# A change to a kernel

A Trainium2 kernel in raw Bass. Each change is traced through the code before it is run; then its result is given, and at the end why.

## The inputs

From the reference program:

~~~python
kernel_name = 'mk_flamingo_gated_d2_seqx_r2_7758e7'
~~~

The reference program's inputs, by name, type and shape:

~~~text
x: float32 [2, 2048, 512]
ctx_1024: float32 [2, 154, 512]
mask_BxS2_ik0: int32 [2, 154]
g_xattn: float32 [2]
g_ffn: float32 [2]
L0_xattn_Wq: float32 [512, 512]
L0_xattn_bq: float32 [512]
L0_xattn_Wk: float32 [512, 512]
L0_xattn_bk: float32 [512]
L0_xattn_Wv: float32 [512, 512]
L0_xattn_bv: float32 [512]
L0_xattn_Wo: float32 [512, 512]
L0_xattn_bo: float32 [512]
L0_ffn_W: float32 [8, 512, 512]
L0_ffn_b: float32 [8, 512]
L0_ffn_logits: float32 [8]
L0_ffn_u: float32 [8]
L1_xattn_Wq: float32 [512, 512]
L1_xattn_bq: float32 [512]
L1_xattn_Wk: float32 [512, 512]
L1_xattn_bk: float32 [512]
L1_xattn_Wv: float32 [512, 512]
L1_xattn_bv: float32 [512]
L1_xattn_Wo: float32 [512, 512]
L1_xattn_bo: float32 [512]
L1_ffn_w1: float32 [2048, 512]
L1_ffn_b1: float32 [2048]
L1_ffn_w2: float32 [512, 2048]
L1_ffn_b2: float32 [512]
~~~

## The kernel

This version passes the check below. Parts that the changes do not touch are left out, as marked.

~~~python
from contextlib import ExitStack
import numpy as np
import concourse.bass as bass
from concourse import mybir
FP32 = mybir.dt.float32
FP32R = mybir.dt.float32r
BF16 = mybir.dt.bfloat16
I32 = mybir.dt.int32
U32 = mybir.dt.uint32
ALU = mybir.AluOpType
ACT = mybir.ActivationFunctionType
AX = mybir.AxisListType
P = 128
B, S, D = 2, 2048, 512
KEYS = 154
HEADS = 16
HD = D // HEADS
# ... lines 18 to 20 left out
CH = D // P
HPG = P // HD
TOK = 512
SUB = TOK // P
TILES = B * S // P
STEPS_B = S // TOK
STEPS = B * STEPS_B
# ... lines 28 to 40 left out
WINDOW = {1: [("Q", 2)], 2: [("Q", 3)], 3: [("PV", 3)], 4: [("WO", 0)], 5: [("WO", 1)], 6: [("WO", 2)],
          7: [("WO", 3), ("PV", 0)], 8: [("XT", 0)], 9: [("XT", 1)], 10: [("XT", 2)], 11: [("XT", 3), ("PV", 1)],
          13: [("Q", 0)], 14: [("Q", 1)], 15: [("PV", 2)]}
DRAIN = {16: [("Q", 2)], 17: [("Q", 3)], 19: [("PV", 3)], 20: [("WO", 0)], 21: [("WO", 1)], 22: [("WO", 2)],
         23: [("WO", 3)]}
OF_BEFORE = (("Q", 2), ("Q", 3), ("PV", 3), ("WO", 0), ("WO", 1), ("WO", 2), ("WO", 3))
OF_NEXT = (("XT", 0), ("XT", 1), ("XT", 2), ("XT", 3), ("Q", 0), ("Q", 1))
def select(table, leave_out):
    events, uses, his = {}, 0, 0
    for k in sorted(table):
        events[k] = []
        for kind, i in table[k]:
            if (kind, i) not in leave_out:
                events[k].append((kind, i, uses, his))
                uses, his = uses + 1, his + (kind != "WO")
# ... lines 56 to 70 stand in the diff
PROLOGUE = 2 * CH
FULL_USES, FULL_HIS = EVENTS["full"][1:]
DENSE = [("OUT", 0), ("XT", 0), ("XT", 1), ("OUT", 1), ("XT", 2), ("XT", 3), ("OUT", 2), ("OUT", 3)]
DENSE_USES = len(DENSE)
def flat(ap):
    return ap.rearrange("p a n -> p (a n)")
def attention_layers(nc, x, ctxT, mask, gates, cols, rows, weights, W0, logits, u, X, ident, final):
    ctx = ExitStack()
    with ctx:
        def sb(name, shape, dt):
            return ctx.enter_context(nc.sbuf_tensor(name, shape, dt))
        def sem(name):
            return ctx.enter_context(nc.semaphore(name))
        wa_hi = sb("wa_hi", [P, CH, D], FP32R)
        wa_lo = sb("wa_lo", [P, CH, D], FP32R)
# ... lines 86 to 91 left out
        xt_hi = sb("xt_hi", [P, CH, TOK], FP32R)
        xt_lo = sb("xt_lo", [P, CH, TOK], FP32R)
# ... lines 94 to 97 left out
        xn = sb("xn", [P, SUB, D], FP32)
# ... lines 99 to 105 left out
        mask_add = sb("mask_add", [P, B, KEYS], FP32)
# ... lines 107 to 122 left out
        gum = sb("gum", [1, 8, OPS], FP32)
        gmax = sb("gmax", [1, OPS], FP32)
        gidx = sb("gidx", [1, OPS], U32)
        ps = ctx.enter_context(nc.psum_tensor("ps", [P, 8, 512], FP32))
        consts = sem("consts")
        zeroed = sem("zeroed")
        k_lo_zero = sem("k_lo_zero")
        small_in = sem("small_in")
        x_in0 = sem("x_in0")
        x_in1 = sem("x_in1")
        x_in2 = sem("x_in2")
        first_qo_in = sem("first_qo_in")
        raw_in = sem("raw_in")
        brow_in = sem("brow_in")
        prep = sem("prep")
        act_prep = sem("act_prep")
        bo_scaled = sem("bo_scaled")
        choice_max = sem("choice_max")
        pick = sem("pick")
        split_hi = sem("split_hi")
        split_lo = sem("split_lo")
        stats_done = sem("stats_done")
        aggr_done = sem("aggr_done")
        f_stats_done = sem("f_stats_done")
        f_aggr_done = sem("f_aggr_done")
        f_eps_done = sem("f_eps_done")
# ... lines 149 to 153 left out
        a_free = sem("a_free")
# ... lines 155 to 168 left out
        raw_a = pT[:, 0:CH, :]
# ... lines 170 to 173 left out
        ctx_t = scf[:, 0:CH * KEYS].rearrange("p (c k) -> p c k", c=CH)
        k_tmp = scf[:, CH * KEYS:2 * CH * KEYS].rearrange("p (c k) -> p c k", c=CH)
        mask_i = scf[:, CH * KEYS:(CH + B) * KEYS].bitcast(I32).rearrange("p (b k) -> p b k", b=B)
        mask_f = scf[:, (CH + B) * KEYS:(CH + 2 * B) * KEYS].rearrange("p (b k) -> p b k", b=B)
        def work(a):
            return ps[:, a % 2, :]
        def dense_bank(n):
            return ps[:, n % 4, :]
        def score_bank(v):
            return ps[:, 2 + v % 4, 0:HALF]
# ... lines 184 to 189 stand in the diff
            nonlocal uses, his
            at[name] = (uses, his)
            uses, his = uses + part_uses, his + part_his
        for l in range(LAYERS):
            part(("kv", l, 0), KV_USES, KV_HIS)
            if l:
                part("dense end", 2 * DENSE_USES - CH, CH)
            part(("prologue", l), PROLOGUE, PROLOGUE)
            part(("first", l, 0), *EVENTS["first"][1:])
            part(("full", l, 0), (STEPS_B - 1) * FULL_USES, (STEPS_B - 1) * FULL_HIS)
            part(("drain", l, 0), *EVENTS["drain"][1:])
# ... lines 201 to 210 stand in the diff
        LN_DENSE = STEPS
        def layer_program(eng, l, kv, prologue, units):
            def one(kind, b, step):
                a, h = at[kind, l, b]
                units(l, b, step, a, h, kind, a)
            def full(b, step, count):
                a, h = at["full", l, b]
                with eng.Fori(0, count) as it:
                    units(l, b, it + step, it * FULL_USES + a, it * FULL_HIS + h, "full", a)
            if l == 0:
                kv(l, 0)
            prologue(l)
            one("first", 0, 0)
            full(0, 1, STEPS_B - 1)
            one("drain", 0, STEPS_B - 1)
# ... lines 226 to 232 stand in the diff
            draining = kind in ("drain", "end")
            ks = range(UNITS, max(DRAIN) + 2) if draining else range(UNITS)
            carried = kind != "first"
            def events_of(k):
                if k == ks[0] - 1:
                    return CARRIED[kind]
                return events.get(k, [])
            return ks, draining, carried, events_of
        def load_biases(queue, l):
            for k in range(3):
                queue.dma_start(bias_cols[:, 3 * l + k, :], cols[l][k]).then_inc(small_in, 16)
        @block.sync
        def _(sp):
            def load_raw(dst, src):
                sp.dma_start(dst, src.rearrange("(c p) n -> p c n", p=P)).then_inc(raw_in, 16)
            def load_kv(l, b):
                load_raw(ctx_t, ctxT[:, b * KEYS:(b + 1) * KEYS])
                load_raw(raw_a, weights[l][1])
                load_raw(raw_b, weights[l][2])
            def load_qo(l):
                sp.wait_ge(a_free, at["kv", l, 0][0] + KV_USES)
                load_raw(raw_a, weights[l][0])
                load_raw(raw_b, weights[l][3])
            def after_values(l, b):
                kind = "end" if b else "drain"
                return at[kind, l, b][0] + EVENTS[kind][0][max(DRAIN) - SUB][0][2] + 1
            xv = x.rearrange("(t p) n -> p t n", p=P)
            def load_x(a, b, arrived):
                sp.dma_start(X[:, a:b, :], xv[:, a:b, :]).then_inc(arrived, 16)
            load_raw(ctx_t, ctxT[:, 0:KEYS])
            load_biases(sp, 0)
            load_raw(raw_a, weights[0][1])
            load_x(0, SUB, x_in0)
            load_raw(raw_b, weights[0][2])
            for k in range(2):
                sp.dma_start(first_qo[k], weights[0][3 * k].rearrange("(c p) n -> p c n", p=P)).then_inc(first_qo_in, 16)
            load_x(SUB, TAIL, x_in1)
            sp.dma_start(bo_row[:, :], rows[0].partition_broadcast(P)).then_inc(brow_in, 16)
            sp.wait_ge(split_lo, 2)
            load_x(TAIL, TILES, x_in2)
# ... lines 273 to 284 stand in the diff
            sp.dma_start(bo_row[:, :], rows[1].partition_broadcast(P)).then_inc(brow_in, 16)
            sp.wait_ge(a_free, after_values(1, 0))
            load_kv(1, 1)
        @block.gpsimd
        def _(pool):
            pool.sem_inc(pn_done, CREDIT)
            pool.memset(k_lo[:, :, :].bitcast(FP32), 0.0).then_inc(k_lo_zero, 1)
            pool.memset(ident[:, :], 0.0).then_inc(consts, 1)
            pool.memset(neg_half[:, :], -0.5).then_inc(consts, 1)
            pool.memset(eps_row[:, :], LN_EPS).then_inc(consts, 1)
# ... lines 295 to 299 left out
            def rstd_of(ln):
                pool.wait_ge(aggr_done, (ln + 1) * SUB)
                pool.tensor_tensor(vareps[:, :], vareps[:, :], meanvar[:, :, 1], ALU.add).then_inc(eps_done, 1)
                pool.wait_ge(eps_done, ln + 1)
                pool.tensor_tensor(rstd[:, :], vareps[:, :], neg_half[:, :], ALU.pow).then_inc(rstd_done, 1)
            def pre_add(ln, n, s):
                if s == 0:
                    pool.wait_ge(xn_ready, (ln + 1) * SUB)
# ... lines 308 to 315 left out
            def prologue(l):
                rstd_of(LN[l])
                pool.wait_ge(bo_scaled, 2 * l + 1)
                for s in range(SUB):
                    pre_add(LN[l], 0, s)
            def final_rstd(of):
                pool.wait_ge(f_aggr_done, of)
                pool.tensor_tensor(f_vareps[:, :], final["meanvar"][:, bass.ds(of * SUB - SUB, SUB), 1], eps_row[:, :],
                                   ALU.add).then_inc(f_eps_done, 1)
                pool.wait_ge(f_eps_done, of)
                pool.tensor_tensor(final["rstd"][:, bass.ds(of * SUB - SUB, SUB)], f_vareps[:, :], neg_half[:, :], ALU.pow)
            def units(l, b, step, a, h, kind, a_static):
                ks, draining, carried, _ = schedule(kind)
                if draining:
                    if (l, kind) == (1, "end"):
                        final_rstd(STEPS)
                    return
                unit0 = (step + l * STEPS) * UNITS
                for k in ks:
                    if k == SUB and kind != "last":
                        rstd_of(step + (LN[l] + 1))
# ... lines 337 to 346 stand in the diff
            rstd_of(LN_DENSE + 1)
            for s in range(SUB):
                pre_add(LN_DENSE + 1, SUB, s)
            with pool.Fori(0, STEPS - 2) as it:
                rstd_of(it + (LN_DENSE + 2))
                for s in range(SUB):
                    pre_add(it + (LN_DENSE + 2), (it + 2) * SUB, s)
            layer_program(pool, 1, lambda l, b: None, prologue, units)
        @block.scalar
        def _(act):
# ... lines 357 to 378 left out
            def upper_of_weights(arrived, n, pairs):
                act.wait_ge(arrived, n)
                for dst, src in pairs:
                    act.activation(dst, src, ACT.Copy).then_inc(split_hi, 1)
            def upper(use, bank, dst, bias=None):
                act.wait_ge(a_full, use + 1)
                if bias is None:
                    act.activation(dst, bank, ACT.Copy).then_inc(hi_done, 1)
                else:
                    act.activation(dst, bank, ACT.Identity, bias=bias).then_inc(hi_done, 1)
            def exps(l, unit0, k, carried):
                free = k + 1 - PR_BUFS
                act.wait_ge(t_full, unit0 + ((free if carried else max(free, 0)) + CREDIT))
                for h in range(HPG):
# ... lines 393 to 396 left out
                    else:
                        if h % 2 == 0:
                            act.wait_ge(max_done, unit0 * 2 + (2 * k + h // 2 + 1 - STEPS * UNITS))
# ... lines 400 to 413 left out
            def event(l, kind, i, bank, use):
                if kind == "XT":
                    upper(use, bank, xt_hi[:, i, :])
                elif kind == "Q":
                    upper(use, bank, q_hi[:, i, :], bias_cols[:, 3 * l, i:i + 1])
                elif kind == "PV":
                    upper(use, bank, ot_hi[:, i, :], bias_cols[:, 3 * l + 2, i:i + 1])
            def kv(l, b):
                if (l, b) == (0, 1):
                    choice()
                a0, _ = at["kv", l, b]
                for g in range(CH):
                    act.wait_ge(a_full, a0 + g + 1)
                    act.activation(k_tmp[:, g, :], work(a0 + g)[:, 0:KEYS], ACT.Identity, scale=SCALE,
                                   bias=bk_scaled[:, l, g:g + 1]).then_inc(k_tmp_done, 1)
                    act.wait_ge(k_tmp_done, (l * B + b) * CH + g + 1)
                    for h in range(HPG):
                        q = slice(h * HD, (h + 1) * HD)
                        i = act.activation(k_hi[q, g, h * KEYS:(h + 1) * KEYS], k_tmp[q, g, :], ACT.Copy)
                    i.then_inc(hi_done, 1)
            def prologue(l):
                if l:
                    act.wait_ge(a_full, at["prologue", l][0])
                raw_q, raw_o = (raw_a, raw_b) if l else first_qo
                arrived = (raw_in, 192) if l else (first_qo_in, 32)
                upper_of_weights(*arrived, ((wa_hi[:, :, :], raw_q),))
                a0, _ = at["prologue", l]
                for i in range(PROLOGUE):
                    event(l, "XT" if i < CH else "Q", i % CH, work(a0 + i), a0 + i)
                    if i == CH:
                        upper_of_weights(*arrived, ((wo_hi[:, :, :], raw_o),))
            def units(l, b, step, a, h, kind, a_static):
                unit0 = (step + l * STEPS) * UNITS
                ks, draining, carried, events_of = schedule(kind)
                for k in ks:
                    for name, i, use, _ in events_of(k - 1):
                        event(l, name, i, work(a_static + use), a + use)
                    if not draining:
# ... lines 452 to 467 stand in the diff
                    dense_step(it * (2 * DENSE_USES) + (a0 + j * DENSE_USES), j, True)
            kv(1, 0)
            dense_step(at["dense end"][0], 0, True)
            layer_program(act, 1, kv, prologue, units)
        @block.vector
        def _(dve):
            dve.sem_inc(s_free, CREDIT)
            dve.memset(k_hi[:, :, :].bitcast(FP32), 0.0).then_inc(zeroed, 1)
            dve.memset(v_rem[:, :, :], 0.0).then_inc(prep, 1)
            dve.wait_ge(small_in, 160)
# ... lines 478 to 502 left out
            def lower_of_weights(arrived, n, done, pairs):
                dve.wait_ge(arrived, n)
                for j, (dst, src, hi) in enumerate(pairs):
                    dve.wait_ge(split_hi, done + j + 1)
                    dve.tensor_tensor(dst, src, hi.bitcast(FP32), ALU.subtract).then_inc(split_lo, 1)
# ... lines 508 to 510 left out
            def aggregates(ln):
                dve.wait_ge(stats_done, (ln + 1) * SUB)
# ... lines 513 to 515 left out
            def normalised(ln, n, which):
                for s in which:
                    if s == 0:
                        dve.wait_ge(rstd_done, ln + 1)
                    dve.tensor_scalar(xn[:, s, :], tile_of(n + s), meanvar[:, s, 0:1], rstd[:, s:s + 1],
                                      ALU.subtract, ALU.mult).then_inc(xn_ready, 1)
            def layer_norm(ln, n):
                statistics(n, range(SUB))
                aggregates(ln)
                normalised(ln, n, range(SUB))
            def lower(hi_count, bank, dst, hi, bias=None):
                dve.wait_ge(hi_done, hi_count)
                if bias is None:
                    dve.tensor_tensor(dst, bank, hi.bitcast(FP32), ALU.subtract).then_inc(a_free, 1)
                else:
                    dve.scalar_tensor_tensor(out=dst, in0=bank, scalar=bias, in1=hi.bitcast(FP32),
                                             op0=ALU.add, op1=ALU.subtract).then_inc(a_free, 1)
            def residual(use, bank, n, gate_col, pre):
                dve.wait_ge(a_full, use + 1)
                dve.wait_ge(pre_added, pre)
                dve.scalar_tensor_tensor(out=tile_of(n), in0=bank, scalar=gate[:, gate_col:gate_col + 1],
                                         in1=tile_of(n), op0=ALU.mult, op1=ALU.add).then_inc(a_free, 1)
# ... lines 538 to 571 left out
            def event(l, kind, i, bank, use, hi_count, step):
                if kind == "XT":
                    lower(hi_count, work(bank), xt_lo[:, i, :], xt_hi[:, i, :])
                elif kind == "Q":
                    lower(hi_count, work(bank), q_lo[:, i, :], q_hi[:, i, :], bias_cols[:, 3 * l, i:i + 1])
                elif kind == "PV":
                    lower(hi_count, work(bank), ot_lo[:, i, :], ot_hi[:, i, :], bias_cols[:, 3 * l + 2, i:i + 1])
                else:
                    residual(use, work(bank), step * SUB + (i - SUB), 2 * l, step * SUB + ((LN[l] - 1) * SUB + i + 1))
            def kv(l, b):
                if (l, b) == (0, 1):
                    choice()
                a0, h0 = at["kv", l, b]
                for g in range(CH):
                    dve.wait_ge(hi_done, h0 + g + 1)
                    for h in range(HPG):
                        q = slice(h * HD, (h + 1) * HD)
                        blk = slice(h * KEYS, (h + 1) * KEYS)
                        i = dve.tensor_tensor(k_lo[q, g, blk], k_tmp[q, g, :], k_hi[q, g, blk].bitcast(FP32), ALU.subtract)
                    i.then_inc(a_free, 1)
                dve.wait_ge(a_full, a0 + CH + 1)
                dve.tensor_copy(v_main[:, :], work(a0 + CH)).then_inc(a_free, 1)
                dve.wait_ge(a_full, a0 + CH + 2)
                for h in range(HPG):
                    q = slice(h * HD, h * HD + REM)
                    i = dve.tensor_copy(v_rem[q, :, h * HD:(h + 1) * HD],
                                        work(a0 + CH + 1)[q, 0:P].rearrange("p (g d) -> p g d", g=CH))
                i.then_inc(a_free, 1)
            def prologue(l):
                raw_q, raw_o = (raw_a, raw_b) if l else first_qo
                arrived = (raw_in, 192) if l else (first_qo_in, 32)
                lower_of_weights(*arrived, 3 * l, ((wa_lo[:, :, :], raw_q, wa_hi[:, :, :]),))
                a0, h0 = at["prologue", l]
                for i in range(PROLOGUE):
                    event(l, "XT" if i < CH else "Q", i % CH, a0 + i, a0 + i, h0 + i + 1, 0)
                    if i == CH:
                        lower_of_weights(*arrived, 3 * l + 1, ((wo_lo[:, :, :], raw_o, wo_hi[:, :, :]),))
                scale_row(2 * l + 1, 2 * l)
# ... lines 610 to 616 stand in the diff
                    early = k == 4 and not draining
                    if early:
                        for name, i, use, hi in events_of(k - 1):
                            event(l, name, i, a_static + use, a + use, h + (hi + 1), step)
                    if not draining:
                        maxima(l, b, unit0, k)
                    if (carried or k >= 1) and k - 1 < UNITS:
                        reciprocals(l, unit0, k - 1)
                    for name, i, use, hi in () if early else events_of(k - 1):
                        of = step + 1 if draining else step
                        event(l, name, i, a_static + use, a + use, h + (hi + 1), of)
                        if (l, name) == (1, "WO"):
                            n = of * SUB + (i - SUB)
                            dve.wait_ge(a_free, a + (use + 1))
                            dve.tensor_reduce(final["max"][:, bass.ds(n, 1)], tile_of(n), axis=AX.X, op=ALU.max)
                            dve.bn_stats(f_stats[:, i, :], tile_of(n)).then_inc(f_stats_done, 1)
                            if i == SUB - 1:
                                dve.wait_ge(f_stats_done, of * (SUB + 1) - 1)
                                dve.memset(wait_pad[:, :], 0.0)
                                for s in range(SUB):
                                    last = dve.bn_aggr(f_meanvar[:, s, :], f_stats[:, s, :])
                                last.then_inc(f_stats_done, 1)
                                dve.wait_ge(f_stats_done, of * (SUB + 1))
                                dve.tensor_copy(final["meanvar"][:, bass.ds(of * SUB - SUB, SUB), :],
# ... lines 641 to 647 stand in the diff
                            aggregates(ln)
                        if SUB <= k < 2 * SUB:
                            normalised(ln, n_next, (k - SUB,))
                if (l, kind, b) == (0, "first", 0):
                    dve.wait_ge(x_in2, 16)
# ... lines 653 to 666 stand in the diff
                for n, (kind, i) in enumerate(DENSE if turned else [e for e in DENSE if e[0] == "OUT"]):
                    if kind == "XT":
                        hi += 1
                        lower(h + hi, dense_bank(n), lo_bufs[1 - j][:, i, :], hi_bufs[1 - j][:, i, :])
                    else:
                        residual(a + n, dense_bank(n), step * SUB + i, 1, step * SUB + (LN_DENSE * SUB + i + 1))
                    if norm:
                        ln, tile = norm
                        if (kind, i) == ("XT", 3):
                            statistics(tile, range(SUB))
                        elif (kind, i) == ("OUT", 2):
                            aggregates(ln)
                        elif (kind, i) == ("OUT", 3):
                            normalised(ln, tile, range(SUB))
            a0, h0 = at["dense"]
            with dve.Fori(0, (STEPS - 2) // 2) as it:
                for j in range(2):
                    step = it * 2 + j
                    dense_step(step, it * (2 * DENSE_USES) + (a0 + j * DENSE_USES), it * (2 * CH) + (h0 + j * CH), j, True,
                               (step + (LN_DENSE + 2), (step + 2) * SUB))
            kv(1, 0)
            a0, h0 = at["dense end"]
            dense_step(STEPS - 2, a0, h0, 0, True, (LN[1], 0))
            dense_step(STEPS - 1, a0 + DENSE_USES, h0 + CH, 1, False, None)
            layer_program(dve, 1, kv, prologue, units)
        @block.tensor
        def _(pe):
            pe.sem_inc(t_full, CREDIT)
            pe.wait_ge(consts, 5)
            def three_passes(out, pairs):
                n = 3 * len(pairs)
                j = 0
                for (w_hi, w_lo), (m_hi, m_lo) in pairs:
                    for w, m in ((w_hi, m_hi), (w_hi, m_lo), (w_lo, m_hi)):
                        last = nc.tensor.matmul(out, w, m, start=(j == 0), stop=(j == n - 1))
                        j += 1
                return last
            def transposes(bank, c, ln):
                for s in range(SUB):
                    if c == 0 and s == 0:
                        pe.wait_ge(xn_ready, (ln + 1) * SUB)
                    last = nc.tensor.transpose(bank[:, s * P:(s + 1) * P], xn[:, s, c * P:(c + 1) * P], ident[:, :])
                last.then_inc(a_full, 1)
            def queries(bank, m):
                ms = slice(m * P, (m + 1) * P)
                three_passes(work(bank), [((wa_hi[:, c, ms], wa_lo[:, c, ms]), (xt_hi[:, c, :], xt_lo[:, c, :]))
                                          for c in range(CH)]).then_inc(a_full, 1)
            def out_rows(bank, s, i_hi, i_lo, w_hi, w_lo):
                q = slice(s * P, (s + 1) * P)
                three_passes(bank, [((i_hi[:, c, q], i_lo[:, c, q]), (w_hi[:, c, :], w_lo[:, c, :]))
                                    for c in range(CH)]).then_inc(a_full, 1)
            def values(bank, g):
                nc.tensor.matmul(work(bank), v_rem[:, g, :], pT[:, HPG, :], start=True, stop=False, skip_group_check=True)
                for h in range(HPG):
                    last = nc.tensor.matmul(work(bank)[h * HD:(h + 1) * HD, :],
                                            v_main[:, (g * HPG + h) * HD:(g * HPG + h + 1) * HD], pT[:, h, :],
                                            start=False, stop=(h == HPG - 1), skip_group_check=True)
                last.then_inc(a_full, 1)
            def kv(l, b):
                a0, _ = at["kv", l, b]
                pe.wait_ge(raw_in, (48, 96, 160, 240)[l * B + b])
                for g in range(CH):
                    if a0 + g >= 2:
                        pe.wait_ge(a_free, a0 + g - 1)
                    for c in range(CH):
                        last = nc.tensor.matmul(work(a0 + g)[:, 0:KEYS], raw_a[:, c, g * P:(g + 1) * P],
                                                ctx_t[:, c, :], start=(c == 0), stop=(c == CH - 1))
                    last.then_inc(a_full, 1)
                pe.wait_ge(a_free, a0 + CH - 1)
                for c in range(CH):
                    last = nc.tensor.matmul(work(a0 + CH), ctx_t[:, c, 0:P], raw_b[:, c, :],
                                            start=(c == 0), stop=(c == CH - 1))
                last.then_inc(a_full, 1)
                pe.wait_ge(a_free, a0 + CH)
                for h in range(HPG):
                    for c in range(CH):
                        last = nc.tensor.matmul(
                            work(a0 + CH + 1)[h * HD:h * HD + REM, 0:P], ctx_t[:, c, P:KEYS],
                            raw_b[:, c, :].rearrange("p (g h d) -> p g h d", g=CH, h=HPG)[:, :, h, :],
                            start=(c == 0), stop=(c == CH - 1))
                last.then_inc(a_full, 1)
            def prologue(l):
                a0, _ = at["prologue", l]
                for c in range(CH):
                    pe.wait_ge(a_free, a0 + c - 1)
                    transposes(work(c), c, LN[l])
                pe.wait_ge(a_free, a0 + CH)
                pe.wait_ge(split_lo, 3 * l + 1)
                for m in range(CH):
                    pe.wait_ge(a_free, a0 + CH + max(m - 1, 0))
                    queries(m, m)
            def units(l, b, step, a, h, kind, a_static):
                unit0 = (step + l * STEPS) * UNITS
                group0 = (step + l * STEPS) * CH
                ks, draining, carried, events_of = schedule(kind)
                if (kind, b) == ("full", 0):
                    pe.wait_ge(split_lo, 3 * l + 2)
                for k in ks:
                    if not draining:
                        g, s = k // SUB, k % SUB
                        q = slice(s * P, (s + 1) * P)
                        if k == 0:
                            pe.wait_ge(a_free, a - AFTER_Q0 if carried else a)
# ... lines 770 to 775 left out
                    for name, i, use, _ in events_of(k):
                        pe.wait_ge(a_free, a + (use if (name, i) in (("WO", 0), ("Q", 0)) else use - 1))
                        bank = a_static + use
                        if name == "WO":
                            out_rows(work(bank), i, ot_hi, ot_lo, wo_hi, wo_lo)
                        elif name == "XT":
                            transposes(work(bank), i, step + (LN[l] + 1))
                        elif name == "Q":
                            queries(bank, i)
                        else:
# ... lines 786 to 788 left out
                            values(bank, i)
                    t = k - LAG_T
                    if (carried or t >= 0) and t < UNITS:
                        pe.wait_ge(pn_done, unit0 + (t + 1 + CREDIT))
                        pe.wait_ge(ptm_out, unit0 + (t + CREDIT))
                        s = t % SUB
                        if s == 0:
                            pe.wait_ge(ptr_out, group0 + (t // SUB + CREDIT))
                        nc.tensor.transpose(PTR[:, s * P:(s + 1) * P], pn_rem[:, t % PR_BUFS, :], ident[:, :])
                        for h in range(HPG):
# ... lines 799 to 808 stand in the diff
                for n, (kind, i) in enumerate(DENSE if turned else [e for e in DENSE if e[0] == "OUT"]):
                    pe.wait_ge(a_free, a + max(n - 3, 0))
                    if kind == "XT":
                        transposes(dense_bank(n), i, step + (LN_DENSE + 1))
                    else:
                        out_rows(dense_bank(n), i, hi_bufs[j], lo_bufs[j], wa_hi, wa_lo)
            a0, _ = at["dense"]
            with pe.Fori(0, (STEPS - 2) // 2) as it:
                for j in range(2):
                    dense_step(it * 2 + j, it * (2 * DENSE_USES) + (a0 + j * DENSE_USES), j, True)
            kv(1, 0)
            a0, _ = at["dense end"]
            dense_step(STEPS - 2, a0, 0, True)
            dense_step(STEPS - 1, a0 + DENSE_USES, 1, False)
            layer_program(pe, 1, kv, prologue, units)
def quantised_ffn(nc, w1, b1_cols, w2, b2_row, gates, out, X, ident, final):
# ... lines 825 to 836 left out
    LOOP_JOBS = sum(len(jobs) for steps in LOOP for jobs in steps)
    LOOPS = (STEPS - 2) // 2
    JOBS = JOBS0 + LOOPS * LOOP_JOBS + CH
    ctx = ExitStack()
    with ctx:
        def sb(name, shape, dt):
            return ctx.enter_context(nc.sbuf_tensor(name, shape, dt))
        def sem(name):
            return ctx.enter_context(nc.semaphore(name))
        xq_t = sb("xq_t", [P, CH, B * S], BF16)
# ... lines 847 to 862 left out
        h_max = sb("h_max", [P, STEPS, FC], FP32)
        col = sb("col", [P, 12, FC], FP32)
        one = sb("one", [P, 16], FP32)
# ... lines 866 to 871 left out
        ps = ctx.enter_context(nc.psum_tensor("ps2", [P, 8, 512], FP32))
# ... lines 873 to 911 left out
        def nothing(*_):
            pass
        def first_pass(eng, job, before_jobs=nothing, after_jobs=nothing, finish=nothing, before_first=nothing,
                       after_step0=nothing):
            def step_of(step, c, j, j_static, pairs, starts, former=None):
                for i in range(PAIRS):
                    before_jobs(step, i, c if starts else None)
                    for kind, idx in pairs[i]:
                        this = (j, j_static, kind, step + 1, idx, c)
# ... lines 921 to 925 left out
            for j, (kind, idx) in enumerate(FIRST_JOBS):
                before_first(j)
                this = (j, j, kind, 0, idx, None)
# ... lines 929 to 938 left out
            last = JOBS0 + LOOPS * LOOP_JOBS
            step_of(STEPS - 1, LOOPS, last, last, LAST, True)
        def tile_of(n):
            return flat(X[:, bass.ds(n, 1), :])
        @block.sync
        def _(sp):
            w1_v, w2_v = w1.rearrange("(f p) d -> p f d", p=P), w2.rearrange("(c p) (r d) -> c p r d", p=P, d=D)
            for c in range(CH):
                sp.dma_start(raw[:, 4 * c:4 * c + 4, :], w1_v[:, 4 * c:4 * c + 4, :]).then_inc(w1_in[c], 16)
            sp.dma_start(b1_c[:, :], b1_cols).then_inc(small_in, 16)
            sp.dma_start(b2_r[:, :], b2_row.partition_broadcast(P)).then_inc(small_in, 16)
            sp.dma_start(gate_raw[:, :], gates.partition_broadcast(P)).then_inc(small_in, 16)
            for c in range(CH):
                sp.wait_ge(scaled, SUB + 4 * c + 4)
                if c:
                    sp.wait_ge(w2_in, 16 * c)
                sp.dma_start(raw[:, 4 * c:4 * c + 4, :], w2_v[c]).then_inc(w2_in, 16)
            ov = out.rearrange("(t p) n -> p t n", p=P)
            with sp.Fori(0, STEPS) as it:
                sp.wait_ge(o_done, it * SUB + SUB)
                sp.dma_start(ov[:, bass.ds(it * SUB, SUB), :], X[:, bass.ds(it * SUB, SUB), :]).then_inc(stored, 16)
            sp.wait_ge(stored, 16 * STEPS)
        @block.gpsimd
        def _(pool):
# ... lines 963 to 969 left out
        def _(act):
            act.sem_inc(h_relued, CREDIT)
            act.wait_ge(consts, 3)
            def copy_out(j, j_static, kind, step, i, c):
                act.wait_ge(turned, j + 1)
                src = turned_bank(j_static).rearrange("p (i q) -> p i q", i=4)
                if kind == "x":
                    dst = xq_t[:, :, bass.ds((step * SUB + i) * P, P)]
                elif kind == "w1":
                    dst = w1_t[:, :, i * P:(i + 1) * P]
                else:
                    dst = w2_t[:, 4 * i:4 * i + 4, bass.ds(c * P, P)]
                act.activation(dst, src, ACT.Copy).then_inc(turned_out, 1)
            def scale_job(j, j_static, kind, step, i, c):
# ... lines 984 to 986 left out
                if kind == "x":
# ... lines 988 to 990 left out
                    a = act.activation(dst, tile_of(n), ACT.Relu, scale=x_scale[:, bass.ds(n, 1)],
                                       bias=x_bias[:, bass.ds(n, 1)])
# ... lines 993 to 995 left out
                else:
                    act.wait_ge(w_scaled, CH + 1 + c)
                    a = act.activation(dst, flat(raw[:, bass.ds(c * 4 + i, 1), :]), ACT.Identity, scale=r_w2[:, :],
# ... lines 999 to 1008 left out
            with act.Fori(0, STEPS) as it:
# ... lines 1010 to 1015 left out
        def _(dve):
# ... lines 1017 to 1037 left out
            def scales_of_w2(c):
                dve.wait_ge(w2_in, c * 16 + 16)
                dve.tensor_reduce(s_w2[:, :], raw[:, bass.ds(c * 4, 4), :], axis=AX.XY, op=ALU.max,
# ... lines 1041 to 1046 left out
            def maximum_of_partitions(j):
                dve.tensor_scalar(diag[:, :], ident[:, :], one[:, 2 * j:2 * j + 1], None, ALU.mult).then_inc(part_max, 1)
                dve.wait_ge(global_max, j + 1)
                step(dve.tensor_reduce(one[:, 2 * j + 1:2 * j + 2], ps[:, 6, P:2 * P], axis=AX.X, op=ALU.max))
            step(dve.tensor_tensor(norm_max[:, :], row_max[:, :], meanvar[:, :, 0], ALU.subtract))
            step(dve.tensor_tensor(norm_max[:, :], norm_max[:, :], rstd[:, :], ALU.mult))
            step(dve.tensor_reduce(one[:, 0:1], norm_max[:, :], axis=AX.X, op=ALU.max))
            maximum_of_partitions(0)
            step(dve.tensor_scalar(one[:, 4:5], one[:, 1:2], Q_EPS, 1.0 / 255.0, ALU.max, ALU.mult))
            step(dve.reciprocal(one[:, 5:6], one[:, 4:5]))
            step(dve.tensor_scalar(x_scale[:, :], rstd[:, :], one[:, 5:6], None, ALU.mult))
# ... lines 1058 to 1077 left out
            def maxima_of_h(step_now, i, c):
                if c is not None and i == SCALES_AT:
                    scales_of_w2(c)
                if c is not None and i == SCALES_AT + 2:
                    dve.wait_ge(srow_full, c + 1)
                    dve.tensor_copy(s2_r[:, bass.ds(c * P, P)], ps[:, 6, 0:P]).then_inc(s2_done, 1)
                dve.wait_ge(m_full, step_now * PAIRS + (i + 1))
                b = pair_banks(i)
                dve.tensor_reduce(flat(h_max[:, bass.ds(step_now, 1), 2 * i:2 * i + 2]), ps[:, b:b + 2, :], axis=AX.X,
                                  op=ALU.max).then_inc(m_free, 1)
            sc1, bq1, v1, t1, k1 = (col[:, j, :] for j in range(5))
            def scale_and_bias_of_h():
                dve.wait_ge(small_in, 48)
                step(dve.tensor_scalar(sc1, s_w1[:, :], one[:, 4:5], None, ALU.mult))
# ... lines 1092 to 1097 left out
            dve.wait_ge(m_free, STEPS * PAIRS + PAIR_CREDIT)
# ... lines 1099 to 1102 left out
            step(dve.tensor_reduce(one[:, 2:3], col[:, 5, :], axis=AX.X, op=ALU.max))
            maximum_of_partitions(1)
            step(dve.tensor_scalar(one[:, 6:7], one[:, 3:4], Q_EPS, 1.0 / 255.0, ALU.max, ALU.mult))
            step(dve.reciprocal(one[:, 7:8], one[:, 6:7]))
            step(dve.tensor_scalar(col[:, 8, :], sc1, one[:, 7:8], None, ALU.mult))
            dve.tensor_scalar(col[:, 9, :], bq1, one[:, 7:8], None, ALU.mult).then_inc(h_scaled, 1)
            dve.wait_ge(gate_done, 1)
            v2, t2, k2 = (row_tmp[:, j, :] for j in range(3))
            step(dve.tensor_scalar(s2_r[:, :], s2_r[:, :], one[:, 6:7], None, ALU.mult))
# ... lines 1112 to 1118 left out
            with dve.Fori(0, STEPS) as it:
# ... lines 1120 to 1134 left out
        def _(pe):
# ... lines 1136 to 1142 left out
            def job(j, j_static, kind, step, i, c, former):
# ... lines 1144 to 1148 left out
                for q in range(4):
                    last = nc.tensor.transpose(turned_bank(j_static)[:, q * P:(q + 1) * P],
                                               rounded[:, j_static % 2, q * P:(q + 1) * P], ident_b[:, :])
                last.then_inc(turned, 1)
            def h_chunk(bank, it, f):
                for c in range(CH):
                    last = nc.tensor.matmul(ps[:, bank, :], w1_t[:, c, f * P:(f + 1) * P],
                                            xq_t[:, c, bass.ds(it * TOK, TOK)], start=(c == 0), stop=(c == CH - 1))
                return last
# ... lines 1158 to 1175 left out
            pe.wait_ge(m_free, STEPS * PAIRS + PAIR_CREDIT)
            spread_maxima(1)
            with pe.Fori(0, STEPS) as it:
# ... lines 1179 to 1181 left out
                for s in range(SUB):
                    pe.wait_ge(o_scaled, it * SUB + (max(s - 1, 0) + CREDIT))
                    for f in range(FC):
                        if s == 0:
                            pe.wait_ge(h_rounded, it * FC + (f + 1 + CREDIT))
                        last = nc.tensor.matmul(ps[:, 4 + s % 2, :], h_q[:, f, s * P:(s + 1) * P], w2_t[:, f, :],
                                                start=(f == 0), stop=(f == FC - 1))
                    last.then_inc(o_full, 1)
def flamingo(nc, x, ctxT, mask, gates, cols, rows, weights, W0, logits, u, w1, b1_cols, w2, b2_row, out):
    ctx = ExitStack()
    with ctx:
        def sb(name, shape, dt):
            return ctx.enter_context(nc.sbuf_tensor(name, shape, dt))
        def sem(name):
            return ctx.enter_context(nc.semaphore(name))
# ... lines 1197 to 1200 left out
        attention_layers(nc, x, ctxT, mask, gates, cols, rows, weights, W0, logits, u, X, ident, final)
        quantised_ffn(nc, w1, b1_cols, w2, b2_row, gates, out, X, ident, final)
def kernel(**inputs):
# ... lines 1204 to 1210 left out
        return nc.dram_tensor(name, a.shape, mybir.dt.from_np(a.dtype), kind="ExternalInput").ap()
# ... lines 1212 to 1214 left out
    x = give("x_in", i["x"].reshape(B * S, D))
    ctxT = give("ctx_T", i["ctx_1024"].reshape(B * KEYS, D).T)
    mask = give("mask_in", i["mask_BxS2_ik0"].reshape(B * KEYS))
# ... lines 1218 to 1225 left out
    W0 = give("W0", i["L0_ffn_W"])
# ... lines 1227 to 1230 left out
    out = nc.dram_tensor("out", (B * S, D), FP32, kind="ExternalOutput").ap()
    flamingo(nc, x, ctxT, mask, gates, cols, rows, weights, W0, logits, u, w1, b1_cols, w2, b2_row, out)
    r = run_bass_kernel_spmd(nc, [arrays], core_ids=[0])
    return r.results[0]["out"].reshape(B, S, D)
~~~

## The check

Each version is built for the chip and then run in the instruction-level simulator with its race detector on. The run must end, and the outputs must be finite and agree with the reference within bounds. A version can fail by a data race, a semaphore race, a deadlock, NaN or inf, wrong values, a read of memory that it has not written, or a refusal by the build. The simulator fills memory that was never written with NaN and refuses most reads of bytes that still belong to an earlier tile.

## Change 1, to the kernel above

~~~diff
--- before.py
+++ after.py
@@ -56,15 +56,16 @@
     return events, uses, his
 EVENTS = {"first": select(WINDOW, OF_BEFORE),
           "full": select(WINDOW, ()),
+          "turn": select(WINDOW, (("Q", 0), ("Q", 1))),
           "last": select(WINDOW, OF_NEXT),
           "drain": select(DRAIN, ()),
           "end": select(DRAIN, (("Q", 2), ("Q", 3)))}
 def carried_from(kind):
     events, uses, his = EVENTS[kind]
     return [(name, i, use - uses, hi - his) for name, i, use, hi in events.get(UNITS - 1, [])]
-CARRIED = {"first": [], "full": carried_from("full"), "last": carried_from("full"), "drain": carried_from("full"),
-           "end": carried_from("last")}
-assert carried_from("first") == carried_from("full")
+CARRIED = {"first": [], "full": carried_from("full"), "turn": carried_from("full"), "last": carried_from("full"),
+           "drain": carried_from("full"), "end": carried_from("last")}
+assert carried_from("first") == carried_from("full") and carried_from("turn") == carried_from("last")
 AFTER_Q0 = EVENTS["full"][1] - 1 - next(u for events in EVENTS["full"][0].values() for n, i, u, _ in events
                                         if (n, i) == ("Q", 0))
 KV_USES, KV_HIS = CH + 2, CH
@@ -184,6 +185,7 @@
         PTM, PTR = ps[:, 6, :], ps[:, 7, :]
         def tile_of(n):
             return flat(X[:, bass.ds(n, 1), :])
+        LAST_WINDOW = ("turn", "last")
         at = {}
         uses = his = 0
         def part(name, part_uses, part_his):
@@ -201,10 +203,10 @@
             part(("kv", l, 1), KV_USES, KV_HIS)
             part(("first", l, 1), *EVENTS["first"][1:])
             part(("full", l, 1), (STEPS_B - 2) * FULL_USES, (STEPS_B - 2) * FULL_HIS)
-            part(("last", l, 1), *EVENTS["last"][1:])
+            kind = LAST_WINDOW[l]
+            part((kind, l, 1), *EVENTS[kind][1:])
             part(("end", l, 1), *EVENTS["end"][1:])
             if l == 0:
-                part("dense start", CH, CH)
                 part("dense", (STEPS - 2) * DENSE_USES, (STEPS - 2) * CH)
         part("end", 0, 0)
         LN = (0, 2 * STEPS)
@@ -226,7 +228,7 @@
             kv(l, 1)
             one("first", 1, STEPS_B)
             full(1, STEPS_B + 1, STEPS_B - 2)
-            one("last", 1, STEPS - 1)
+            one(LAST_WINDOW[l], 1, STEPS - 1)
             one("end", 1, STEPS - 1)
         def schedule(kind):
             events = EVENTS[kind][0]
@@ -273,12 +275,13 @@
             sp.wait_ge(a_free, after_values(0, 0))
             load_kv(0, 1)
             sp.wait_ge(pick, 10)
-            sp.wait_ge(a_free, after_values(0, 1))
+            sp.wait_ge(a_free, at["turn", 0, 1][0] + next(use for events in EVENTS["turn"][0].values()
+                                                          for name, i, use, _ in events if (name, i) == ("XT", 3)) + 1)
             idx = sp.value_load(gidx[0:1, 0:1], min_val=0, max_val=OPS - 1)
-            sp.dma_start(raw_a, W0[bass.ds(idx, 1), :, :].rearrange("a (c p) n -> p (a c) n", p=P)).then_inc(raw_in, 16)
+            sp.dma_start(xn[:, :, :], W0[bass.ds(idx, 1), :, :].rearrange("a (c p) n -> p (a c) n", p=P)).then_inc(raw_in, 16)
             sp.wait_ge(pre_added, STEPS * SUB)
             sp.dma_start(bo_row[:, :], rows[LAYERS][bass.ds(idx, 1), :].partition_broadcast(P)).then_inc(brow_in, 16)
-            sp.wait_ge(split_lo, 3)
+            sp.wait_ge(a_free, after_values(0, 1))
             load_kv(1, 0)
             load_qo(1)
             sp.wait_ge(pre_added, 2 * STEPS * SUB)
@@ -337,10 +340,9 @@
                     normalise(unit0 + k, k % PR_BUFS)
                     if k == 13 and l == 1 and not (kind == "first" and b == 0):
                         final_rstd(step)
-                    if k in (8, 10, 12, 14) and kind != "last":
+                    if k in (8, 10, 12, 14) and kind in ("first", "full"):
                         pre_add(step + (LN[l] + 1), (step + 1) * SUB, (k - 8) // 2)
             layer_program(pool, 0, lambda l, b: None, prologue, units)
-            rstd_of(LN_DENSE)
             pool.wait_ge(bo_scaled, 2)
             for s in range(SUB):
                 pre_add(LN_DENSE, 0, s)
@@ -452,16 +454,14 @@
                         exps(l, unit0, k, carried)
                     if l == 0 and (carried or k >= LAG_T) and k - LAG_T < UNITS:
                         copy_pT(unit0, k - LAG_T)
+                    if (l, kind, k) == (0, "end", max(DRAIN) - 2):
+                        upper_of_weights(raw_in, 112, ((wa_hi[:, :, :], xn[:, :, :]),))
             layer_program(act, 0, kv, prologue, units)
-            upper_of_weights(raw_in, 112, ((wa_hi[:, :, :], raw_a),))
             bufs = (xt_hi, ot_hi)
             def dense_step(a, j, turned):
                 for n, (kind, i) in enumerate(DENSE):
                     if kind == "XT" and turned:
                         upper(a + n, dense_bank(n), bufs[1 - j][:, i, :])
-            a0, _ = at["dense start"]
-            for c in range(CH):
-                upper(a0 + c, work(c), xt_hi[:, c, :])
             a0, _ = at["dense"]
             with act.Fori(0, (STEPS - 2) // 2) as it:
                 for j in range(2):
@@ -610,7 +610,9 @@
             def units(l, b, step, a, h, kind, a_static):
                 unit0 = (step + l * STEPS) * UNITS
                 ks, draining, carried, events_of = schedule(kind)
-                ln, n_next = step + (LN[l] + 1), (step + 1) * SUB
+                ln, n_next = step + (LN[l] + 1), 0 if kind == "turn" else (step + 1) * SUB
+                if kind == "turn":
+                    dve.wait_ge(a_free, at["full", l, 1][0])
                 if (l, kind, b) == (0, "first", 0):
                     dve.wait_ge(x_in1, 16)
                 for k in ks:
@@ -641,7 +643,9 @@
                                                 f_meanvar[:, :, :]).then_inc(f_aggr_done, 1)
                     if l == 1 and (carried or k >= LAG_T) and k - LAG_T < UNITS:
                         copy_pT(unit0, k - LAG_T)
-                    if kind in ("first", "full"):
+                    if (l, kind, k) == (0, "end", max(DRAIN) - 1):
+                        lower_of_weights(raw_in, 112, 2, ((wa_lo[:, :, :], xn[:, :, :], wa_hi[:, :, :]),))
+                    if kind in ("first", "full", "turn"):
                         if k < SUB:
                             statistics(n_next, (k,))
                         if k == SUB - 1:
@@ -653,14 +657,9 @@
             dve.wait_ge(x_in0, 16)
             layer_norm(LN[0], 0)
             layer_program(dve, 0, kv, prologue, units)
-            dve.wait_ge(a_free, at["dense start"][0])
-            layer_norm(LN_DENSE, 0)
-            lower_of_weights(raw_in, 112, 2, ((wa_lo[:, :, :], raw_a, wa_hi[:, :, :]),))
+            dve.wait_ge(a_free, at["dense"][0])
             scale_row(2, 1)
             hi_bufs, lo_bufs = (xt_hi, ot_hi), (xt_lo, ot_lo)
-            a0, h0 = at["dense start"]
-            for c in range(CH):
-                lower(h0 + c + 1, work(c), xt_lo[:, c, :], xt_hi[:, c, :])
             layer_norm(LN_DENSE + 1, SUB)
             def dense_step(step, a, h, j, turned, norm):
                 hi = 0
@@ -799,10 +798,6 @@
                             i = nc.tensor.transpose(PTM[:, h * P:(h + 1) * P], pr[:, t % PR_BUFS, h, 0:P], ident[:, :])
                         i.then_inc(t_full, 1)
             layer_program(pe, 0, kv, prologue, units)
-            a0, _ = at["dense start"]
-            for c in range(CH):
-                pe.wait_ge(a_free, a0 + c - 1)
-                transposes(work(c), c, LN_DENSE)
             pe.wait_ge(split_lo, 3)
             hi_bufs, lo_bufs = (xt_hi, ot_hi), (xt_lo, ot_lo)
             def dense_step(step, a, j, turned):
~~~

### Trace

1. Hunks in order.
   - EVENTS gains "turn": WINDOW without Q0 and Q1 but with XT0..3. CARRIED and its assert follow.
   - LAST_WINDOW maps layer 0 to "turn" and layer 1 to "last". The `at` table drops "dense start".
   - SP loads W0 into `xn` instead of `raw_a`, once a_free covers turn's XT3. Its wait on split_lo 3 before load_kv(1, 0) becomes a wait on a_free.
   - Pool restricts pre_add to first/full and drops its separate rstd_of(LN_DENSE).
   - ACT splits wa_hi from `xn` in "end" at k = 21. The dense-start uppers go.
   - DVE uses n_next = 0 in turn, adds an a_free wait, and splits wa_lo in "end" at k = 22. The dense-start norm and lowers go.
   - PE drops the dense-start transposes.

2. Do the use counts stay consistent? WINDOW at k = 15 holds ("PV", 2), which is the last use in both turn and last, so the carried entry is (use -1, hi -1) for each and the assert holds. Turn's four XT uses replace the four of "dense start". Every engine reads `at`, so at["dense"][0] is common to all. PE waits a_free >= a + max(n-3, 0) before each dense bank, so all earlier work banks are free. Counts agree.

3. Layer-norm numbering. STEPS = 2 * 2048 / 512 = 8, and LN_DENSE = 8. In turn step = 7, so `ln` = 7 + 0 + 1 = 8. Earlier norms 0..7 leave xn_ready at 32; turn's four `normalised` calls at k = 4..7 bring it to 36. `transposes(..., step + (LN[l] + 1))` waits (8 + 1) * 4 = 36. Pool's rstd_of at k == SUB runs because kind != "last", and takes the place of the removed call. Each norm still gets one rstd.

4. Are tiles 0..3 of X final when turn takes their statistics? Their residuals belong to step 0 and run in the WO events of the next window. `dve.wait_ge(a_free, at["full", l, 1][0])` covers every use before layer 0's second full section, so they have completed. Pool's pre_add of those tiles for the dense layer waits xn_ready 36 and bo_scaled 2, so it follows DVE's reads. The body of pre_add is partly left out.

5. pre_added totals. The prologue gives 4, and seven first/full windows (1 + 3 + 1 + 2) give 28, so 32 = STEPS * SUB. That meets SP's wait before the bo_row load. No deadlock there.

6. Is `xn` free when W0 lands in it? SP waits `at["turn", 0, 1][0]` plus XT3's use plus 1. DVE's a_free increment for XT3 comes from `lower`, which waits hi_done. ACT's `upper` in turn waits a_full, set by the last transpose. The Trainium skill's TensorE page states matmuls complete in program order, so all four channels' reads of xn are over. DVE's own writes finished before xn_ready 36. The destination is [128, 4, 512] and the source view has the same shape. The next writer, layer_norm(LN_DENSE + 1), comes after DVE's wait for a_free at["dense"][0], which counts the WO2 and WO3 residuals that DVE issues after the lower split, and that split waited for ACT's read through split_hi 3. Ordered.

7. May wa_hi and wa_lo be replaced during "end"? Their last layer-0 readers are Q2 and Q3 at k = 1, 2 of turn. ACT and DVE have both consumed the a_full counts of those and of later uses by end's k = 21. PE's remaining work in end is PV and WO, which use wo and ot. split_hi goes 1, 2, then 3; `lower_of_weights(raw_in, 112, 2, ...)` waits split_hi 3. PE's dense steps wait split_lo 3. That closes.

8. The new early load_kv(1, 0): does it overwrite live bytes? after_values(0, 1) uses max(DRAIN) - SUB = 23 - 4 = 19, the PV3 event. Its a_free increment follows the PV3 matmuls, so raw_a, which lies in pT, is no longer read by PE. W0 no longer occupies raw_a. raw_b's definition is left out. The printed lines give no overlap with xn.

9. What does raw_in count, now that the split_lo wait is gone? Increments in issue order are as follows.
   - ctx, raw_a, raw_b for (0,0): 48.
   - load_kv(0, 1): 96.
   - W0: 112.
   - load_kv(1, 0): three more, up to 160.

   ACT waits `raw_in, 112` and must mean "W0 has landed". DVE waits the same value. By the 96 point PE has consumed kv(0, 1), so those 96 are settled before W0 is issued.

10. Can anything but W0 supply the step from 96 to 112? SP issues W0, waits pre_added 32, starts bo_row, waits `a_free, after_values(0, 1)`, then issues load_kv(1, 0). None of these waits concerns W0's arrival. pre_added is Pool's progress in earlier windows, and a_free for PV3 is DVE's progress. DVE's PV3 lower runs at end's k = 20, after ACT's PV3 upper at k = 20. ACT's raw_in wait stands at k = 21, later in ACT's stream. So a_free for PV3 can release SP before ACT has passed its wait, and load_kv's three DMAs can add 48 while W0 is still in flight.

11. Does queue order repair this? All four DMAs come from SP. The Trainium skill's DMA page says completion is not FIFO per issuing engine, and that two DMAs in flight sharing one semaphore let a wait pass before the first has landed, since the later one's early engine completions fill the count. With W0 at, say, 8 of 16 and ctx_t at 8, raw_in reads 112 and ACT reads half-loaded xn. The removed `sp.wait_ge(split_lo, 3)` was exactly the line that kept load_kv(1, 0) behind the consumers of 112, because split_lo 3 follows both raw_in waits.

12. Is the same pattern otherwise guarded? load_qo(1) waits for a_free past kv(1, 0), which follows PE's raw_in 160. The FFN's SP loop waits w2_in 16 * c before the next load. x_in0..2 are separate semaphores. Only the 112 wait is now exposed. PE's wait for 160 still needs all four DMAs, so it is sound.

13. Weighing. The counts, norm numbering, bank handover, xn reuse and weight replacement all close. The open place is raw_in at 112, which increments of load_kv(1, 0) can meet as well as W0's. In likely timing W0, issued around turn's k = 12, lands well before, so values would come out right and no NaN would show. The missing order is nevertheless a property of the program that a race detector sees, and a data race on xn would only follow from it. The forecast is a semaphore race on raw_in.

Verdict before the run: it fails with a semaphore race (chance of passing: 22 in 100).

### Result

The version failed with a semaphore race.

~~~text
SemaphoreRace: SP (I-92) increments semaphore 108:raw_in from 112 to 128 and is not ordered after Activation (I-2162)'s wait for it >= 112, which can be met by SP (I-84) (incremented it to 112) and also by this update: on hardware the wait may pass after either.
~~~

## Trying a fix

Step 10 found this fault. I-84 is W0's DMA, which takes `raw_in` to 112; I-92 is the first DMA of `load_kv(1, 0)`, taking it to 128. I-2162 is the `raw_in, 112` wait of ACT. SP must follow that wait and DVE's, so `split_lo` 3 returns.

~~~diff
--- before.py
+++ after.py
@@ -283,4 +283,5 @@
             sp.dma_start(bo_row[:, :], rows[LAYERS][bass.ds(idx, 1), :].partition_broadcast(P)).then_inc(brow_in, 16)
             sp.wait_ge(a_free, after_values(0, 1))
+            sp.wait_ge(split_lo, 3)
             load_kv(1, 0)
             load_qo(1)
~~~

DVE raises `split_lo` to 3 after its own wait for 112 and after `split_hi` 3, which follows ACT's wait. SP then adds 16 only behind both. W0 is issued before the new wait, so no cycle forms, and `kv(1, 0)` is needed only after the dense loop. W0 stays in `xn`, and the split stays in "end". The remaining risk is a second race on left-out lines, which the first report would have hidden. Chance of passing: 87 in 100.

The patched version passed the check.

The run confirms that the added wait removes the reported race, in the check; the patched version was not run on a chip. It cures the fault: `load_kv(1, 0)` now follows both 112 waits. It gives up step 8's early load beside the W0 split. "SP must follow that wait and DVE's" is too strict: an SP wait for `raw_in` 112 before `load_kv(1, 0)` would order its increments after those that both waits counted, and a semaphore for W0 alone is another place to mend.

## Why change 1 failed

A wait for at least a count is safe from a later increment when that increment is ordered after the wait, or after the increments that the wait counted. Here it was ordered after neither. Before the change, `sp.wait_ge(split_lo, 3)` kept `load_kv(1, 0)` behind the consumers of W0. The Trainium skill's DMA page states that two DMAs in flight on one semaphore let a wait pass early, so a chip could split a half-loaded `xn`.

On a chip. Not run on a chip.

The trace in hindsight. The forecast was right. Steps 10 and 11 decided it. Recounted: 48, 96, 112, 160 for `raw_in`; 4 + 28 = 32 for `pre_added`; 36 for `xn_ready`; k = 20, 21, 22 for the "end" order; 96 + 8 + 8 = 112. One clause of step 7 is wrong: it says that PV and WO use wo and ot, but PV's `values` reads `v_rem`, `v_main` and `pT`. The clause also passes over PE's transposes of `pr` and `pn_rem`, which run in "end" while `k - LAG_T` is below `UNITS`; the value of `LAG_T` is left out. None of these reads `wa_hi` or `wa_lo`, so the step's conclusion holds. Step 4 left part of `pre_add` unseen and step 8 left `raw_b` unseen; that W0 "lands well before" (step 13) was a guess, while its issue around turn's k = 12 follows from DVE's XT3 `lower` there. The patched version keeps the `xn` reuse and the "turn" window and passes, which settles the doubt of step 4 for the check only. It holds `load_kv(1, 0)` back until the split at k = 22.

To carry over. When a change removes a wait that held back later DMAs, list every wait for an earlier count of the semaphore those DMAs increment and check that they are still issued after that wait, or after the increments that it counted; otherwise restore one of these orders or give the earlier DMA its own semaphore.
